# A change to a kernel

A Trainium2 kernel in raw Bass. Each change is traced through the code before it is run; then its result is given, and at the end why.

## The inputs

From the reference program:

~~~python
kernel_name = 'mk_macaron_d2_jaxref_r8_44bf91'
~~~

The reference program's inputs, by name, type and shape:

~~~text
L0_attn_x: float32 [8, 512, 128]
L0_attn_qkv_w: float32 [384, 128]
L0_attn_proj_w: float32 [128, 128]
L0_attn_alpha_log: float32 [16]
L0_attn_beta_log: float32 [16]
L0_ffn_router_w: float32 [8, 128]
L0_ffn_w1_all: float32 [8, 128, 128]
L0_ffn_w2_all: float32 [8, 128, 128]
L1_attn_in_proj_weight: float32 [384, 128]
L1_attn_in_proj_bias: float32 [384]
L1_attn_out_proj_weight: float32 [128, 128]
L1_attn_out_proj_bias: float32 [128]
L1_ffn_w_gate: float32 [352, 128]
L1_ffn_w_up: float32 [352, 128]
L1_ffn_w_down: float32 [128, 352]
~~~

## The kernel

This version passes the check below. Parts that the changes do not touch are left out, as marked.

~~~python
import concourse.bass as bass
import concourse.mybir as mybir
from contextlib import ExitStack
F32 = mybir.dt.float32
U32 = mybir.dt.uint32
ACT = mybir.ActivationFunctionType
ALU = mybir.AluOpType
AX = mybir.AxisListType.X
P = 128
B, T, C = 8, 512, 128
TPB = T // P
NT = B * TPB
GROUPS = B
# ... lines 14 to 25 left out
def ds(start, size):
    return bass.ds(start, size)
class Chain:
# ... lines 29 to 32 left out
    def add(self, ins):
        ins.then_inc(self.sem, 1)
        self.k += 1
        return self.k
    def need(self, k):
        self.eng.wait_ge(self.sem, self.base + k)
    def settle(self):
        self.need(self.k)
    def link(self, ins):
        self.add(ins)
        self.settle()
def macaron(nc, x, qkv_w, proj_w, alpha_log, beta_log, router_w, w1, w2,
            in_w, in_b, out_w, out_b, w_gate, w_up, w_down, out):
    with ExitStack() as ctx:
        def sb(name, shape, dt=F32):
            return ctx.enter_context(nc.sbuf_tensor(name, shape, dt))
        def sem(name):
            return ctx.enter_context(nc.semaphore(name))
        x_sb = sb("x_sb", [P, NT, C])
        ident = sb("ident", [P, P])
        causal = sb("causal", [P, CH])
        headsel = sb("headsel", [P, HQ])
        blockdiag = sb("blockdiag", [P, P])
# ... lines 56 to 62 stand in the diff
        rraw = sb("rraw", [E, C])
        fraw = sb("fraw", [P, 6 * P + FK])
        wT = sb("wT", [P, 8, P])
        rT = sb("rT", [P, E])
        w1_sb = sb("w1_sb", [P, E, P])
        w2_sb = sb("w2_sb", [P, E, C])
        gateT = sb("gateT", [P, FK])
# ... lines 70 to 76 stand in the diff
        meanvar = sb("meanvar", [P, 8, 2])
        vareps = sb("vareps", [P, 8])
        rstd = sb("rstd", [P, 8])
        negmean = sb("negmean", [P, 8])
        shift = sb("shift", [P, 8])
        xn = sb("xn", [P, 8, C])
        xnT = sb("xnT", [P, 8 * P])
        relu_h = sb("relu_h", [P, 2, T])
        sq_h = sb("sq_h", [P, 2, T])
        logits = sb("logits", [P, TPB, E])
        diff = sb("diff", [P, TPB, E, E])
        rank = sb("rank", [P, TPB, E])
        top = sb("top", [P, TPB])
        ex = sb("ex", [P, TPB, E])
        exs = sb("exs", [P, TPB, E])
        den = sb("den", [P, TPB])
        gates = sb("gates", [P, TPB, E])
        shared = sb("shared", [P, 12288])
        def part(start, n, pattern, **dims):
            return shared[:, start:start + n].rearrange(pattern, **dims)
        phi_q = sb("phi_q", [P, T])
        phi_k = sb("phi_k", [P, T])
        q_bd = part(0, 4096, "p (s h t) -> p s h t", s=2, h=HQ)
        k_tok = sb("k_tok", [P, TPB, C])
        v_tok = sb("v_tok", [P, 2, TPB, C])
# ... lines 102 to 105 left out
        qT = part(0, 1024, "p (b t) -> p b t", b=B)
        kT = part(1024, 1024, "p (b t) -> p b t", b=B)
        v_att = part(2048, 1024, "p (b f) -> p b f", b=B)
        sc = part(3072, 1024, "p (b a h) -> p b a h", b=B, a=B)
        prod = part(4096, 8192, "p (s a f) -> p s a f", s=B, a=B)
        turned = sb("turned", [P, B, P])
        red = sb("red", [P, B, H])
        rec = sb("rec", [P, B, H])
        ffn_work = sb("ffn_work", [P, 5 * TPB * FI + 2 * TPB * C + 128])
# ... lines 115 to 119 left out
        fq_x = fq_bufs("fq_x", 5 * TPB * FI, TPB * C)
# ... lines 121 to 125 left out
        def bank(k, *dims):
            n = 1
            for d in dims:
                n *= d
            v = ps[:, k, 0:n]
            if len(dims) == 2:
                v = v.rearrange("p (a b) -> p a b", a=dims[0])
            if len(dims) == 3:
                v = v.rearrange("p (a b c) -> p a b c", a=dims[0], b=dims[1])
            return v
        s_ident, s_const = sem("s_ident"), sem("s_const")
        s_x0, s_x, s_w, s_fw, s_w12 = sem("s_x0"), sem("s_x"), sem("s_w"), sem("s_fw"), sem("s_w12")
        s_head, s_par = sem("s_head"), sem("s_par")
        s_prep_pe, s_prep_act, s_prep_dve = sem("s_prep_pe"), sem("s_prep_act"), sem("s_prep_dve")
        s_fv, s_fm, s_fq = sem("s_fv"), sem("s_fm"), sem("s_fq")
        s_prep_pool, s_fraw0 = sem("s_prep_pool"), sem("s_fraw0")
        s_out = sem("s_out")
        s_passed_dve, s_passed_pe, s_passed_pool = sem("s_passed_dve"), sem("s_passed_pe"), sem("s_passed_pool")
        PHASES = ["moe_a", "linatt", "moe_b", "ffn_a", "att", "ffn_b"]
        NAMES = ["dve_chain", "pool_chain", "var_ready", "rstd_ready", "xn_ready",
                 "tr_done", "xnT_ready", "x_done"]
        MORE = {
            "moe": ["logits_done", "sub_ready", "exp_ready", "up_done", "relu_done", "sq_ready", "down_done",
                    "out_free"],
            "linatt": ["qk_done", "phi_ready", "qbd_ready", "qall_zero", "qall_ready", "kv_done", "ktok_ready",
                       "vtok_ready",
                       "state_done", "state_masked", "prefix_ready", "score_done", "probs_ready",
# ... lines 153 to 159 stand in the diff
        }
        S = {ph: {n: sem(f"{ph}_{n}") for n in NAMES + MORE[ph.split("_")[0]]} for ph in PHASES}
        wqkvT, projT, inT, woT = wT[:, 0:3, :], wT[:, 3, :], wT[:, 4:7, :], wT[:, 7, :]
        def tile_b(i, j):
# ... lines 164 to 169 stand in the diff
            return type(i) is not int or i < n
        def linatt_bodies(eng, body):
            body(0, 0)
            with eng.Fori(0, (GROUPS - 4) // 2) as pair:
                body(2 * pair + 1, 1)
                body(2 * pair + 2, 0)
            for i in range(GROUPS - 3, GROUPS):
                body(i, i % 2)
        block = ctx.enter_context(nc.Block())
        @block.sync
        def _(sp_q):
            sp_q.dma_start(x_sb[:, 0:TPB, :], x[0, :, :].rearrange("(c p) f -> p c f", p=P)).then_inc(s_x0, 16)
            sp_q.dma_start(rraw[:, :], router_w).then_inc(s_w, 16)
            sp_q.dma_start(wraw[:, 0:3, :], qkv_w.rearrange("(k p) f -> p k f", p=P)).then_inc(s_w, 16)
            sp_q.dma_start(wraw[:, 3, :], proj_w).then_inc(s_w, 16)
            sp_q.dma_start(wraw[:, 4:7, :], in_w.rearrange("(k p) f -> p k f", p=P)).then_inc(s_w, 16)
            sp_q.dma_start(wraw[:, 7, :], out_w).then_inc(s_w, 16)
            for b in range(1, B):
                sp_q.dma_start(x_sb[:, TPB * b:TPB * b + TPB, :],
                               x[b, :, :].rearrange("(c p) f -> p c f", p=P)).then_inc(s_x, 16)
# ... lines 190 to 197 left out
            with sp_q.Fori(0, GROUPS) as i:
                sp_q.wait_ge(last["x_done"], i + 1)
                sp_q.dma_start(out[ds(i, 1), :, :].rearrange("a (c p) f -> p (a c) f", p=P),
# ... lines 201 to 203 left out
        def _(pool):
            prep = Chain(pool, s_prep_pool)
            one = prep.link
            one(nc.gpsimd.memset(ident[:, :], 0.0))
            one(nc.gpsimd.memset(minus_half[:, :], -0.5))
            one(nc.gpsimd.affine_select(out=ident[:, :], in_=ident[:, :], compare_op=ALU.not_equal, fill=1.0,
                                        base=0, pattern=[[-1, P]], channel_multiplier=1))
            pool.sem_inc(s_ident, 1)
            nc.gpsimd.memset(fraw[:, :], 0.0).then_inc(s_fraw0, 1)
            def ln_group(s, i, n):
                pool.wait_ge(s["var_ready"], i + 1)
                pool.sem_inc(s_passed_pool, 1)
                nc.gpsimd.tensor_scalar(vareps[:, 0:n], meanvar[:, 0:n, 1], LN_EPS, None,
                                        ALU.add).then_inc(s["pool_chain"], 1)
                nc.gpsimd.tensor_scalar(negmean[:, 0:n], meanvar[:, 0:n, 0], -1.0, None,
                                        ALU.mult).then_inc(s["pool_chain"], 1)
                pool.wait_ge(s["pool_chain"], 3 * i + 2)
                nc.gpsimd.tensor_tensor(rstd[:, 0:n], vareps[:, 0:n], minus_half[:, 0:n],
                                        ALU.pow).then_inc(s["pool_chain"], 1)
                pool.wait_ge(s["pool_chain"], 3 * i + 3)
                nc.gpsimd.tensor_tensor(shift[:, 0:n], negmean[:, 0:n], rstd[:, 0:n],
                                        ALU.mult).then_inc(s["rstd_ready"], 1)
            ln_group(S["moe_a"], 0, TPB)
            one(nc.gpsimd.memset(blockdiag[:, :], 1.0))
            one(nc.gpsimd.memset(causal[:, :], 1.0))
# ... lines 229 to 235 stand in the diff
            one(nc.gpsimd.affine_select(out=tiebreak[:, :, :], in_=tiebreak[:, :, :], compare_op=ALU.is_ge, fill=0.5,
                                    base=0, pattern=[[-1, E], [1, E]], channel_multiplier=0))
            for c in range(NCH):
                v = causal[CH * c:CH * c + CH, :]
                one(nc.gpsimd.affine_select(out=v, in_=v, compare_op=ALU.is_ge, fill=0.0, base=0,
                                        pattern=[[1, CH]], channel_multiplier=-1))
                v = headsel[CH * c:CH * c + CH, :]
                one(nc.gpsimd.affine_select(out=v, in_=v, compare_op=ALU.is_ge, fill=0.0, base=0,
                                        pattern=[[-HD, HQ]], channel_multiplier=1))
            bd = blockdiag[:, :].rearrange("p (h d) -> p h d", d=HD)
            one(nc.gpsimd.affine_select(out=bd, in_=bd, compare_op=ALU.is_ge, fill=0.0, base=0,
                                    pattern=[[-HD, H], [0, HD]], channel_multiplier=1))
            one(nc.gpsimd.affine_select(out=bd, in_=bd, compare_op=ALU.is_ge, fill=0.0, base=HD - 1,
                                    pattern=[[HD, H], [0, HD]], channel_multiplier=-1))
            for c in range(NCH):
                v = headsel[CH * c:CH * c + CH, :]
                one(nc.gpsimd.affine_select(out=v, in_=v, compare_op=ALU.is_ge, fill=0.0, base=HD - 1,
                                        pattern=[[HD, HQ]], channel_multiplier=-1))
            pool.sem_inc(s_const, 1)
            def linatt_prefix(s, i, side):
                st = state[:, side, :, :, :].rearrange("p j c f -> p (j c) f")
                pool.wait_ge(s["state_masked"], 4 * i + 4)
                for k in range(1, TPB * NCH - 1):
                    nc.gpsimd.tensor_tensor(st[:, k, :], st[:, k, :], st[:, k - 1, :],
                                            ALU.add).then_inc(s["prefix_ready"], 1)
                    pool.wait_ge(s["prefix_ready"], i * (TPB * NCH - 2) + k)
            for ph in PHASES:
                s = S[ph]
                if ph == "linatt":
                    nc.gpsimd.memset(q_all, 0.0).then_inc(s["qall_zero"], 1)
                    ln_group(s, 0, TPB)
                    ln_group(s, 1, TPB)
                    linatt_prefix(s, 0, 0)
                    with pool.Fori(0, GROUPS // 2 - 1) as pair:
                        i = 2 * pair
                        ln_group(s, i + 2, TPB)
                        linatt_prefix(s, i + 1, 1)
                        ln_group(s, i + 3, TPB)
# ... lines 274 to 281 stand in the diff
        @block.scalar
        def _(act):
            act.dma_start(head_par[:, 0:1], alpha_log.rearrange("(h a) -> h a", a=1).to_broadcast([H, HD])
                          .rearrange("h (d a) -> h d a", a=1)).then_inc(s_head, 16)
            act.dma_start(head_par[:, 1:2], beta_log.rearrange("(h a) -> h a", a=1).to_broadcast([H, HD])
                          .rearrange("h (d a) -> h d a", a=1)).then_inc(s_head, 16)
            act.dma_start(w1_sb[:, :, :], w1.rearrange("e c f -> c e f")).then_inc(s_w12, 16)
            act.dma_start(w2_sb[:, :, :], w2.rearrange("e f c -> f e c")).then_inc(s_w12, 16)
# ... lines 290 to 296 stand in the diff
            nc.scalar.activation(sp[:, 1, :], sp[:, 0, :], ACT.Exp, scale=-1.0).then_inc(s_prep_act, 1)
            act.wait_ge(s_prep_act, 2)
            nc.scalar.activation(sp[:, 2, :], sp[:, 1, :], ACT.Ln, bias=1.0).then_inc(s_prep_act, 1)
            def magnitude(v, m):
                return nc.scalar.activation(m, v, ACT.Abs, scale=2.0 ** 22)
            act.wait_ge(s_prep_pe, 1)
            nc.scalar.activation(rT[:, :], bank(0, E), ACT.Copy).then_inc(s_prep_act, 1)
            act.wait_ge(s_prep_pe, 2)
            nc.scalar.activation(wT[:, 0:4, :], bank(1, 4, P), ACT.Copy).then_inc(s_prep_act, 1)
            act.wait_ge(s_prep_pe, 3)
            nc.scalar.activation(wT[:, 4:7, :].rearrange("p a (h d) -> p a h d", d=HD),
                                 bank(2, 3 * P).rearrange("p (h a d) -> p a h d", a=3, d=HD), ACT.Copy)
            nc.scalar.activation(wT[:, 7, :], bank(2, 4, P)[:, 3, :], ACT.Copy).then_inc(s_prep_act, 1)
            def fp4_weights_out():
                act.wait_ge(s_prep_pe, 4)
                nc.scalar.activation(gateT[:, :], bank(3, FK), ACT.Copy).then_inc(s_prep_act, 1)
                act.wait_ge(s_prep_pe, 5)
                nc.scalar.activation(upT[:, :], bank(4, FK), ACT.Copy).then_inc(s_prep_act, 1)
                act.wait_ge(s_prep_pe, 6)
                nc.scalar.activation(downT[:, :, :], bank(5, 3, P), ACT.Copy).then_inc(s_prep_act, 1)
                act.wait_ge(s_const, 1)
                nc.scalar.activation(headcols[:, H:2 * H], blockdiag[:, :].rearrange("p (h d) -> p h d", d=HD)[:, :, 0],
                                     ACT.Copy).then_inc(s_prep_act, 1)
            def normalise(s, i, n, tile, begin=0, into=0):
# ... lines 321 to 324 left out
                if n != TPB // 2:
                    a.then_inc(s["xn_ready"], 1)
# ... lines 327 to 329 left out
            def moe(s, nxt, first):
# ... lines 331 to 333 left out
                def body(i, more, side):
                    for e in range(E):
# ... lines 336 to 352 left out
                        if e == 6 and not more and first:
                            evac_xnT(nxt, 0)
                if first:
                    normalise(s, 0, TPB, tile_b)
                    evac_xnT(s, 0)
                with act.Fori(0, GROUPS // 2 - 1) as pair:
# ... lines 359 to 363 left out
            def linatt(s, nxt):
                def front(i, side):
                    act.wait_ge(s["kv_done"], 2 * i + 2)
                    nc.scalar.activation(v_tok[:, side, :, :], bank(0, TPB, C), ACT.Copy).then_inc(s["vtok_ready"], 1)
# ... lines 368 to 397 left out
            def att(s):
# ... lines 399 to 419 left out
                def scores_half(i, k):
                    act.wait_ge(s["score_done"], 2 * i + k + 1)
                    nc.scalar.activation(turned[:, 4 * k:4 * k + 4, :], bank(6 + k, 4, P),
                                         ACT.Copy).then_inc(s["scT_ready"], 1)
                def ctx_half(i, k):
                    act.wait_ge(s["ctx_done"], B * i + 4 * k + 4 + B)
                    nc.scalar.activation(turned[:, 4 * k:4 * k + 4, :], bank(6 + k, 4, P), ACT.Identity,
                                         bias=in_b_col[:, 2:3]).then_inc(s["ctxT_ready"], 1)
                def ahead(i):
                    act.wait_ge(s["tr_done"], 2 * i)
                    normalise(s, i, B, tile_t)
# ... lines 431 to 445 left out
                act.wait_ge(s_par, 64)
                normalise(s, 0, B, tile_t)
# ... lines 448 to 452 left out
                with act.Fori(0, TPB - 2) as i:
# ... lines 454 to 456 left out
            def ffn(s, first):
# ... lines 458 to 490 left out
                if not first:
# ... lines 492 to 499 left out
                with act.Fori(0, GROUPS - 2) as i:
# ... lines 501 to 503 left out
            moe(S["moe_a"], S["linatt"], True)
            linatt(S["linatt"], S["moe_b"])
            moe(S["moe_b"], S["ffn_a"], False)
            fp4_weights_out()
            ffn(S["ffn_a"], True)
            att(S["att"])
            ffn(S["ffn_b"], False)
        @block.vector
        def _(dve):
# ... lines 513 to 515 left out
            class Fp4:
# ... lines 517 to 523 left out
                def wide(self, a):
                    return a.unsqueeze(2).to_broadcast([P, self.nblk, BLK])
                def largest(self):
                    self.t = self.ch.add(nc.vector.tensor_reduce(self.mx, self.src3, AX, ALU.max,
                                                                 apply_absolute_value=True))
                def scales(self):
                    self.ch.need(self.t)
                    self.ch.add(nc.vector.tensor_scalar(self.sl, self.mx, -1.0 / 6.0, -1e-12, ALU.mult, ALU.min))
                    self.t = self.ch.add(nc.vector.tensor_scalar(self.rs, self.mx, (1.0 + 2.0 ** -22) / 6.0, 1e-12,
                                                                 ALU.mult, ALU.max))
                def inverse(self):
                    self.ch.need(self.t)
                    self.t = self.ch.add(nc.vector.reciprocal(self.rs, self.rs))
# ... lines 537 to 540 left out
                def snap(self):
                    dve.wait_ge(self.sized, self.nth)
                    self.t = self.ch.add(nc.vector.scalar_tensor_tensor(self.v, self.m, MAGIC, self.v, ALU.max, ALU.add))
                def unbias(self):
                    self.ch.need(self.t)
                    self.t = self.ch.add(nc.vector.scalar_tensor_tensor(self.v, self.m, MAGIC, self.v, ALU.max,
# ... lines 547 to 551 left out
            prep.add(nc.vector.tensor_scalar(sp[:, 3, :], head_par[:, :], 0.0, None, ALU.max))
            w4 = Fp4(prep, fq_h, fraw[:, :], blocks(fraw[:, :]), blocks(fraw[:, :]), s_fv, s_fm, 1, s_fq)
            def denominator_base():
                dve.wait_ge(s_prep_act, 3)
                prep.link(nc.vector.tensor_tensor(sp[:, 4, :], sp[:, 3, :], sp[:, 2, :], ALU.add))
                prep.link(nc.vector.tensor_scalar(sp[:, 5, :], sp[:, 4, :], 1e-6, None, ALU.add))
# ... lines 558 to 560 left out
            def denominator_part(k):
                tokens = slice(P * k, P * k + P)
                prep.link(nc.vector.reciprocal(pos[:, tokens], pos[:, tokens]))
                for hh in range(HQ):
                    prep.add(nc.vector.tensor_scalar(rden[:, hh, tokens], pos[:, tokens], headsel[:, hh:hh + 1], None,
                                                     ALU.mult))
            def ln_sums(ch, i, tiles, tile):
                for j in tiles:
                    ch.add(nc.vector.bn_stats(stats[:, j, :], tile(i, j)))
            def ln_moments(s, ch, n):
                ch.settle()
                dve.sem_inc(s_passed_dve, 1)
                for j in range(n):
                    ch.add(nc.vector.bn_aggr(meanvar[:, j, :], stats[:, j, :]))
                ch.settle()
                dve.sem_inc(s["var_ready"], 1)
# ... lines 577 to 579 left out
            def moe(s, nxt, first):
                ch = Chain(dve, s["dve_chain"])
                def gating(i, between):
                    tb = tiebreak[:, :, :].rearrange("p a b -> p (a b)").unsqueeze(1).to_broadcast([P, TPB, E * E])
                    df = diff[:, :, :, :].rearrange("p j a b -> p j (a b)")
                    dve.wait_ge(s["logits_done"], i + 1)
                    copied = ch.add(nc.vector.tensor_copy(logits[:, :, :], bank(1, TPB, E)))
                    between(0)
                    ch.need(copied)
                    ch.add(nc.vector.tensor_reduce(top[:, :], logits[:, :, :], AX, ALU.max))
                    for j in range(TPB):
                        l = logits[:, j, :]
                        compared = ch.add(nc.vector.tensor_tensor(diff[:, j, :, :], l.unsqueeze(1).to_broadcast([P, E, E]),
                                                                  l.unsqueeze(2).to_broadcast([P, E, E]), ALU.subtract))
                    between(1)
                    ch.need(compared)
                    nc.vector.tensor_tensor(ex[:, :, :], logits[:, :, :],
                                            top[:, :].unsqueeze(2).to_broadcast([P, TPB, E]),
                                            ALU.subtract).then_inc(s["sub_ready"], 1)
                    lifted = ch.add(nc.vector.scalar_tensor_tensor(df, df, TIE, tb, ALU.mult, ALU.add))
                    between(2)
                    ch.need(lifted)
                    ahead = ch.add(nc.vector.tensor_scalar(df, df, 0.0, None, ALU.is_gt))
                    between(3)
                    ch.need(ahead)
                    ch.link(nc.vector.tensor_reduce(rank[:, :, :], diff[:, :, :, :], AX, ALU.add))
                def gating_end(i):
# ... lines 607 to 609 left out
                    ch.link(nc.vector.tensor_reduce(den[:, :], ex[:, :, :], AX, ALU.add))
                    ch.link(nc.vector.reciprocal(den[:, :], den[:, :]))
                    ch.link(nc.vector.scalar_tensor_tensor(gates[:, :, :], ex[:, :, :], 0.5,
                                                           den[:, :].unsqueeze(2).to_broadcast([P, TPB, E]),
                                                           ALU.mult, ALU.mult))
                def body(i, more, ahead):
                    gating_end(i)
                    def accumulate(e, j):
                        if j == 0:
                            dve.wait_ge(s["down_done"], i * E + e + 3)
                            dve.wait_ge(s["out_free"], i * E + e + 4)
                        t = nc.vector.scalar_tensor_tensor(tile_b(i, j), bank(4 + e % 4, TPB, C)[:, j, :],
                                                           gates[:, j, e:e + 1], tile_b(i, j), ALU.mult, ALU.add)
                        if j == TPB - 1:
                            t.then_inc(s["out_free"], 1)
                    for e in range(E):
# ... lines 626 to 630 left out
                        if e == 5 and more:
                            dve.wait_ge(s["xn_ready"], i + 2)
# ... lines 633 to 636 left out
                        if e == 5 and not more:
                            dve.wait_ge(nxt["xn_ready"], 1)
                            ln_stats(nxt, ch, 1, TPB, tile_b)
                        if not first and more and not ahead:
# ... lines 641 to 646 left out
                dve.sem_inc(s["out_free"], 4)
                if first:
                    dve.wait_ge(s_x0, 16)
                    ln_stats(s, ch, 0, TPB, tile_b)
                    dve.wait_ge(s_x, 16 * (B - 1))
                    dve.wait_ge(s["xn_ready"], 1)
# ... lines 653 to 656 left out
                with dve.Fori(0, GROUPS - 2) as i:
                    ch.start(i * PER["moe"] + pre)
                    body(i, True, True)
                    assert ch.k == PER["moe"], ("moe", ch.k)
                ch.start((GROUPS - 2) * PER["moe"] + pre)
                body(GROUPS - 2, True, False)
                body(GROUPS - 1, False, False)
                dve.wait_ge(s["out_free"], GROUPS * E + 4)
            def linatt(s, nxt):
                ch = Chain(dve, s["dve_chain"])
                bd = blockdiag[:, :].unsqueeze(1).to_broadcast([P, TPB, P])
                def features(i):
                    dve.wait_ge(s["qk_done"], 2 * i + 1)
                    nc.vector.tensor_scalar(phi_k[:, :], bank(2, T), 0.0, ATT_EPS, ALU.max, ALU.add).then_inc(s["phi_ready"], 1)
                    dve.wait_ge(s["kv_done"], 2 * i + 1)
                    nc.vector.tensor_scalar(k_tok[:, :, :], bank(3, TPB, C), 0.0, ATT_EPS, ALU.max,
                                            ALU.add).then_inc(s["ktok_ready"], 1)
                    dve.wait_ge(s["qk_done"], 2 * i + 2)
                    nc.vector.tensor_scalar(phi_q[:, :], bank(1, T), 0.0, ATT_EPS, ALU.max, ALU.add).then_inc(s["phi_ready"], 1)
# ... lines 676 to 686 left out
                def scores(i, j, side):
                    dve.wait_ge(s["score_done"], TPB * i + j + 1)
                    nc.vector.tensor_tensor(probs[:, side, j, :, :], bank(4 + j % 2, H, CH),
                                            causal[:, :].unsqueeze(1).to_broadcast([P, H, CH]),
                                            ALU.mult).then_inc(s["probs_ready"], 1)
                def pick(i, c):
# ... lines 693 to 697 left out
                    nc.vector.tensor_reduce(attT[:, :, :].rearrange("p j (c n) -> p j c n", c=NCH)[:, :, c, :],
                                            picked[:, c % 2, :, :, :].rearrange("p j h n -> p j n h"),
                                            AX, ALU.add).then_inc(s["attT_ready"], 1)
                def residual(i):
                    dve.wait_ge(s["proj_done"], i + 1)
                    nc.vector.tensor_tensor(group_b(i), bank(2, TPB, C), group_b(i), ALU.add).then_inc(s["x_done"], 1)
                def body(i, side):
                    if known_below(i, GROUPS - 1):
                        ch.start(i * PER["linatt"] + pre)
                    if known_below(i, GROUPS - 2):
                        dve.wait_ge(s["xn_ready"], i + 2)
                        ln_stats(s, ch, i + 2, TPB, tile_b)
                        assert ch.k == PER["linatt"], ("linatt", ch.k)
                    elif i == GROUPS - 2:
                        dve.wait_ge(s["xn_ready"], GROUPS)
# ... lines 713 to 748 left out
                prep.settle()
                pre = ch.k
                linatt_bodies(dve, body)
                dve.wait_ge(nxt["xn_ready"], 1)
# ... lines 753 to 755 left out
            def att(s, nxt):
                ch = Chain(dve, s["dve_chain"])
                def qk(i, b):
                    if b in (0, 4):
                        dve.wait_ge(s["lin_ready"], 6 * i + 3 + b // 4)
                    dve.wait_ge(s["ctx_done"], B * i + b + 1)
                    nc.vector.tensor_tensor(prod[:, b, :, :], kT[:, :, :],
                                            qT[:, b, :].unsqueeze(1).to_broadcast([P, B, P]),
                                            ALU.mult).then_inc(s["qk_ready"], 1)
                def less_max(i, k):
                    dve.wait_ge(s["sc_turned"], 2 * i + k + 1)
                    scores = bank(4 + k, 4, B, H)
                    ch.link(nc.vector.tensor_reduce(red[:, 4 * k:4 * k + 4, :], scores.rearrange("p b a h -> p b h a"),
                                                    AX, ALU.max))
                    nc.vector.tensor_tensor(sc[:, 4 * k:4 * k + 4, :, :], scores,
                                            red[:, 4 * k:4 * k + 4, :].unsqueeze(2).to_broadcast([P, 4, B, H]),
                                            ALU.subtract).then_inc(s["sub_ready"], 1)
                def normal(i, k):
                    dve.wait_ge(s["exp_ready"], 2 * i + k + 1)
                    half, r = sc[:, 4 * k:4 * k + 4, :, :], rec[:, 4 * k:4 * k + 4, :]
                    ch.link(nc.vector.tensor_reduce(r, half.rearrange("p b a h -> p b h a"), AX, ALU.add))
                    ch.link(nc.vector.reciprocal(r, r))
                    ch.link(nc.vector.tensor_tensor(half, half, r.unsqueeze(2).to_broadcast([P, 4, B, H]), ALU.mult))
                def pv(i, b):
                    if b == 0:
                        dve.wait_ge(s["lin_ready"], 6 * i + 6)
                    dve.wait_ge(s["score_done"], 2 * i + b // 4 + 1)
                    nc.vector.tensor_tensor(prod[:, b, :, :].rearrange("p a (h d) -> p a h d", h=H),
                                            v_att[:, :, :].rearrange("p a (h d) -> p a h d", h=H),
                                            sc[:, b, :, :].unsqueeze(3).to_broadcast([P, B, H, HD]),
# ... lines 786 to 796 stand in the diff
                        dve.wait_ge(s["xn_ready"], i + 2)
                        ln_stats(s, ch, i + 2, B, tile_t)
                    normal(i, 0)
                    for b in range(4):
                        pv(i, b)
                    less_max(i, 1)
                    normal(i, 1)
                    for b in range(4, B):
                        pv(i, b)
                    if more:
                        for b in range(B):
# ... lines 808 to 813 stand in the diff
                ln_sums(ch, 0, [B - 1], tile_t)
                ln_moments(s, ch, B)
                ln_sums(ch, 1, range(B), tile_t)
                dve.wait_ge(s["xn_ready"], 1)
                ln_moments(s, ch, B)
                for b in range(B):
                    qk(0, b)
                pre = ch.k
                with dve.Fori(0, TPB - 2) as i:
                    ch.start(i * PER["att"] + pre)
                    body(i, True, True)
                    assert ch.k == PER["att"], ("att", ch.k)
# ... lines 826 to 831 stand in the diff
                def residual(i):
                    dve.wait_ge(s["down_done"], i * TPB + TPB)
                    nc.vector.scalar_tensor_tensor(group_b(i), bank(7, TPB, C), 0.5, group_b(i),
                                                   ALU.mult, ALU.add).then_inc(s["x_done"], 1)
                def x_stream(i):
                    start = TPB if type(i) is int and i == 1 else 0
                    xflat = xn[:, start:start + TPB, :].rearrange("p j f -> p (j f)")
                    return Fp4(ch, fq_x, xflat, blocks(xflat), blocks(xflat), s["x_divided"], s["x_sized"], i + 1,
                               s["xq_ready"])
                def x_alone(i):
                    dve.wait_ge(s["xn_ready"], i + 1)
                    x4 = x_stream(i)
                    x4.largest()
                    x4.scales()
                    x4.inverse()
                    x4.divide()
                    x4.snap()
                    x4.unbias()
                    x4.rescale()
                def body(i, ahead, behind):
                    if ahead:
# ... lines 853 to 866 left out
                    if ahead:
                        dve.wait_ge(s["xn_ready"], i + 3)
# ... lines 869 to 881 left out
                if not first:
                    dve.wait_ge(s["xn_ready"], 1)
# ... lines 884 to 890 left out
                with dve.Fori(1, GROUPS - 2) as i:
                    ch.start((i - 1) * PER["ffn"] + pre)
                    body(i, True, True)
                    assert ch.k == PER["ffn"], ("ffn", ch.k)
                pre += (GROUPS - 3) * PER["ffn"]
# ... lines 896 to 898 left out
                if first:
                    dve.wait_ge(s["x_done"], GROUPS - 1)
                    ln_sums(ch, 0, range(B - 1), tile_t)
                residual(GROUPS - 1)
                dve.wait_ge(s["x_done"], GROUPS)
            moe(S["moe_a"], S["linatt"], True)
            linatt(S["linatt"], S["moe_b"])
            moe(S["moe_b"], S["ffn_a"], False)
            ffn(S["ffn_a"], True)
            att(S["att"], S["ffn_b"])
            ffn(S["ffn_b"], False)
        @block.tensor
        def _(pe):
# ... lines 912 to 920 left out
            def fp4_weights_turned():
                pe.wait_ge(s_fq, 1)
                pe.wait_ge(S["moe_b"]["out_free"], 4 + E * (GROUPS - 1) + 6)
# ... lines 924 to 929 left out
            def mm(o, a, b, start=True, stop=True, **kw):
                return nc.tensor.matmul(o, a, b, start=start, stop=stop, **kw)
            def tok(j):
                return xnT[:, P * j:P * j + P]
            def transposes(s, i):
                pe.wait_ge(s["xn_ready"], i + 1)
# ... lines 936 to 938 left out
            def moe(s, nxt, first):
                def router(i, side):
                    pe.wait_ge(s["xnT_ready"], i + 1)
                    for j in range(TPB):
                        t = mm(bank(1, TPB, E)[:, j, :], tok(TPB * side + j), rT[:, :])
                    t.then_inc(s["logits_done"], 1)
                def up(i, e, side):
                    if e >= 2:
                        pe.wait_ge(s["relu_done"], i * E + e - 1)
                    mm(bank(2 + e % 2, T), w1_sb[:, e, :], xnT[:, T * side:T * side + T]).then_inc(s["up_done"], 1)
                def down(i, e):
                    pe.wait_ge(s["sq_ready"], i * E + e + 1)
                    pe.wait_ge(s["out_free"], i * E + e + 1)
                    for j in range(TPB):
                        t = mm(bank(4 + e % 4, TPB, C)[:, j, :], sq_h[:, e % 2, P * j:P * j + P], w2_sb[:, e, :])
                    t.then_inc(s["down_done"], 1)
                def body(i, more, side):
                    for e in range(E):
# ... lines 957 to 966 left out
                        if e == 5 and not more and first:
                            transposes(nxt, 0)
                pe.sem_inc(s["down_done"], 2)
                if first:
                    transposes(s, 0)
                else:
                    pe.wait_ge(S["linatt"]["x_done"], GROUPS)
                router(0, 0)
                up(0, 0, 0)
                with pe.Fori(0, GROUPS // 2 - 1) as pair:
# ... lines 977 to 981 left out
            def linatt(s, nxt):
                def project_in(i):
                    pe.wait_ge(s["xnT_ready"], i + 1)
                    mm(bank(2, T), wqkvT[:, 1, :], xnT[:, 0:T]).then_inc(s["qk_done"], 1)
                    for a, k in ((1, 3), (2, 0)):
                        for j in range(TPB):
                            t = mm(bank(k, TPB, C)[:, j, :], tok(j), wqkvT[:, a, :])
                        t.then_inc(s["kv_done"], 1)
                    mm(bank(1, T), wqkvT[:, 0, :], xnT[:, 0:T]).then_inc(s["qk_done"], 1)
                def states(i, half, side):
# ... lines 992 to 998 left out
                    for j in range(TPB):
                        for c in (2 * half, 2 * half + 1):
                            r = slice(CH * c, CH * c + CH)
                            t = mm(bank(4 + c % 2, TPB, P)[:, j, :], k_tok[r, j, :], v_tok[r, side, j, :],
                                   tile_position=(CH * c, 0))
                    t.then_inc(s["state_done"], 1)
                def scores(i):
                    pe.wait_ge(s["phi_ready"], 2 * i + 2)
                    pe.wait_ge(s["qall_ready"], HQ * i + HQ)
                    for j in range(TPB):
# ... lines 1009 to 1012 left out
                        pe.sem_inc(s_passed_pe, 1)
                        for c in range(NCH):
                            cols = slice(P * j + CH * c, P * j + CH * c + CH)
                            t = mm(bank(4 + j % 2, H, CH)[CH * c:CH * c + CH, :, :], phi_k[:, cols],
                                   q_all[:, :, cols], tile_position=(0, CH * c))
                        t.then_inc(s["score_done"], 1)
                def attend(i, half, side):
                    if half == 0:
                        pe.wait_ge(s["probs_ready"], HQ * i + HQ)
                        pe.wait_ge(s["prefix_ready"], (TPB * NCH - 2) * i + TPB * NCH - 2)
                        pe.sem_inc(s_passed_pe, 1)
                    for c in (2 * half, 2 * half + 1):
                        if half == 1:
                            pe.wait_ge(s["att_used"], NCH * i + c - 1)
                        first = 1 if c == 0 else 0
                        for j in range(first, TPB):
                            pj, pc = divmod(NCH * j + c - 1, NCH)
                            mm(bank(6 + c % 2, TPB, P)[:, j, :], state[:, side, pj, pc, :],
                               q_bd[:, side, :, P * j + CH * c:P * j + CH * c + CH],
                               start=j == first, stop=True, skip_group_check=True)
                    for j in range(TPB):
                        for c in (2 * half, 2 * half + 1):
                            r = slice(CH * c, CH * c + CH)
                            for g in range(HQ):
                                t = mm(bank(6 + c % 2, TPB, P)[CH * g:CH * g + CH, j, :],
# ... lines 1038 to 1041 left out
                def project_out(i):
# ... lines 1043 to 1045 left out
                    for j in range(TPB):
                        t = mm(bank(2, TPB, C)[:, j, :], attT[:, j, :], projT)
                    t.then_inc(s["proj_done"], 1)
# ... lines 1049 to 1073 left out
            def att(s):
                def transposes_b(i):
                    pe.wait_ge(s["xn_ready"], i + 1)
                    if type(i) is not int:
                        pe.wait_ge(s["out_free"], 2 * i)
# ... lines 1079 to 1085 left out
                def make_qk(i):
                    for n in range(4):
# ... lines 1088 to 1090 left out
                        mm(bank(2 + n % 2, T), inT[:, 1 - n // 2, :],
                           xnT[:, T * (n % 2):T * (n % 2) + T]).then_inc(s["lin_done"], 1)
                def make_v(i):
                    for n in range(4, 6):
                        slot(i, n)
                        for j in range(4):
                            t = mm(bank(2 + n % 2, 4, C)[:, j, :], tok(4 * (n % 2) + j), inT[:, 2, :])
                        t.then_inc(s["lin_done"], 1)
                def score(i, k):
                    pe.wait_ge(s["qk_ready"], B * i + 4 * k + 4)
                    for odd in range(2):
                        sel = headcols[:, H - H * odd:3 * H - H * odd]
                        for pair in range(4):
                            r = slice(CH * pair, CH * pair + CH)
                            t = mm(bank(6 + k, 4, P)[r, :, :], sel, prod[:, 4 * k:4 * k + 4, 2 * pair + odd, :],
                                   start=odd == 0, stop=odd == 1, tile_position=(0, CH * pair))
                    t.then_inc(s["score_done"], 1)
                def turn(i, k):
                    pe.wait_ge(s["scT_ready"], 2 * i + k + 1)
                    for j in range(4):
                        t = nc.tensor.transpose(bank(4 + k, 4, P)[:, j, :], turned[:, 4 * k + j, :], ident[:, :])
                    t.then_inc(s["sc_turned"], 1)
                def context(i, b):
                    pe.wait_ge(s["pv_ready"], B * i + b + 1)
                    for a in range(B):
                        t = mm(bank(6 + b // 4, 4, P)[:, b % 4, :], prod[:, b, a, :], ident[:, :],
                               start=a == 0, stop=a == B - 1)
                    t.then_inc(s["ctx_done"], 1)
# ... lines 1119 to 1127 stand in the diff
                    turn(i, 0)
                    score(i, 1)
                    if more:
                        transposes_b(i + 1)
                    turn(i, 1)
                    if more:
                        make_qk(i + 1)
                    for b in range(B):
                        context(i, b)
                    if more:
                        make_v(i + 1)
                    project_out(i, 0)
                    project_out(i, 1)
                pe.wait_ge(s_par, 64)
                pe.sem_inc(s["ctx_done"], B)
                transposes_b(0)
                make_qk(0)
                make_v(0)
                with pe.Fori(0, TPB - 1) as i:
                    body(i, True)
                body(TPB - 1, False)
            def ffn(s, first):
                def gate_up(i):
                    pe.wait_ge(s["xnT_ready"], i + 1)
                    for j in range(TPB):
                        if j >= 2:
                            pe.wait_ge(s["silu_ready"], i * TPB + j - 1)
                        mm(bank(1 + j % 2, FI), tok(j), gateT[:, 0:FI]).then_inc(s["gate_done"], 1)
                        if j >= 2:
                            pe.wait_ge(s["up_ready"], i * TPB + j - 1)
                        mm(bank(3 + j % 2, FI), tok(j), upT[:, 0:FI]).then_inc(s["up_done"], 1)
# ... lines 1159 to 1162 left out
                def down(i, j):
                    pe.wait_ge(s["hT_ready"], i * TPB + j + 1)
                    for k in range(3):
                        t = mm(bank(7, TPB, C)[:, j, :], hqT[:, j % 2, k, :], downT[:, k, :], start=k == 0, stop=k == 2)
# ... lines 1167 to 1176 left out
                    if ahead:
                        x_transposes(i + 2)
                    pe.wait_ge(s["hq_ready"], i + 1)
                    hidden_transposes(i, 0)
                    hidden_transposes(i, 1)
                    for j in range(TPB):
                        down(i, j)
                        if j + 2 < TPB:
                            hidden_transposes(i, j + 2)
                x_transposes(0)
                gate_up(0)
                x_transposes(1)
                with pe.Fori(0, GROUPS - 2) as i:
                    body(i, True, False)
                body(GROUPS - 2, False, False)
                body(GROUPS - 1, False, True)
            moe(S["moe_a"], S["linatt"], True)
            linatt(S["linatt"], S["moe_b"])
            moe(S["moe_b"], S["ffn_a"], False)
            fp4_weights_turned()
# ... lines 1197 to 1203 stand in the diff
def kernel(**inputs):
    import numpy as _np
    import concourse.bacc as _bacc
    from concourse import mybir as _mybir
    from concourse.bass_utils import run_bass_kernel_spmd as _run
    nc = _bacc.Bacc("TRN2", target_bir_lowering=False, num_devices=1)
    arrays, args = {}, []
    for name in _INS:
        a = _np.ascontiguousarray(inputs[name])
        arrays[f"in_{name}_dram"] = a
        args.append(nc.dram_tensor(f"in_{name}_dram", a.shape, _mybir.dt.from_np(a.dtype), kind="ExternalInput").ap())
    out = nc.dram_tensor("out_0_dram", (B, T, C), F32, kind="ExternalOutput").ap()
    macaron(nc, *args, out)
    r = _run(nc, [arrays], core_ids=[0])
    return r.results[0]["out_0_dram"]
~~~

## The check

Each version is built for the chip and then run in the instruction-level simulator with its race detector on. The run must end, and the outputs must be finite and agree with the reference within bounds. A version can fail by a data race, a semaphore race, a deadlock, NaN or inf, wrong values, a read of memory that it has not written, or a refusal by the build. The simulator fills memory that was never written with NaN and refuses most reads of bytes that still belong to an earlier tile.

## Change 1, to the kernel above

~~~diff
--- before.py
+++ after.py
@@ -56,7 +56,6 @@
         headcols = sb("headcols", [P, 3 * H])
         tiebreak = sb("tiebreak", [P, E, E])
         minus_half = sb("minus_half", [P, 8])
-        ones_row = sb("ones_row", [1, P])
         pos = sb("pos", [P, T])
         rden = sb("rden", [P, HQ, T])
         wraw = sb("wraw", [P, 8, P])
@@ -70,7 +69,7 @@
         upT = sb("upT", [P, FK])
         downT = sb("downT", [P, 3, P])
         in_b_col = sb("in_b_col", [P, 3])
-        out_b_row = sb("out_b_row", [1, C])
+        out_b_all = sb("out_b_all", [P, C])
         head_par = sb("head_par", [P, 2])
         sp = sb("sp", [P, 8, 2])
         stats = sb("stats", [P, 8, 6])
@@ -153,7 +152,7 @@
                        "att_done", "att_used", "attT_ready", "proj_done"],
             "att": ["lin_done", "lin_ready", "qk_ready", "score_done", "scT_ready", "sc_turned", "sub_ready",
                     "exp_ready", "pv_ready",
-                    "ctx_done", "ctxT_ready", "proj_done", "out_free"],
+                    "ctx_done", "ctxT_ready", "proj_done", "out_free", "bias_added"],
             "ffn": ["gate_done", "up_done", "silu_ready", "up_ready", "hid_done", "xq_ready",
                     "h_divided", "h_sized", "x_divided", "x_sized", "hq_ready",
                     "htr_done", "hT_ready", "down_done"],
@@ -164,6 +163,9 @@
             return x_sb[:, ds(i * TPB + j, 1), :].rearrange("p a f -> p (a f)")
         def group_b(i):
             return x_sb[:, ds(i * TPB, TPB), :]
+        x_by_slot = x_sb[:, :, :].rearrange("p (b i) f -> p i b f", i=TPB)
+        def slots_t(i, first, n):
+            return x_by_slot[:, ds(i, 1), first:first + n, :].rearrange("p a b f -> p (a b) f")
         def tile_t(i, b):
             return x_sb[:, ds(i + TPB * b, 1), :].rearrange("p a f -> p (a f)")
         def known_below(i, n):
@@ -229,7 +231,6 @@
             one(nc.gpsimd.memset(headsel[:, :], 1.0))
             one(nc.gpsimd.memset(tiebreak[:, :, :], -0.5))
             one(nc.gpsimd.memset(headcols[:, :], 0.0))
-            one(nc.gpsimd.memset(ones_row[:, :], 1.0))
             one(nc.gpsimd.memset(hq[:, :, FI:FK], 0.0))
             one(nc.gpsimd.iota(pos[:, :], pattern=[[1, T]], base=1, channel_multiplier=0,
                            allow_small_or_imprecise_dtypes=True))
@@ -274,8 +275,19 @@
                         linatt_prefix(s, i + 2, 0)
                     linatt_prefix(s, GROUPS - 1, 1)
                 elif ph == "att":
-                    with pool.Fori(0, TPB) as i:
-                        ln_group(s, i, B)
+                    def add_bias(i):
+                        pool.wait_ge(s["xn_ready"], i + 1)
+                        nc.gpsimd.tensor_tensor(slots_t(i, 0, B), slots_t(i, 0, B),
+                                                out_b_all[:, :].unsqueeze(1).to_broadcast([P, B, C]),
+                                                ALU.add).then_inc(s["bias_added"], 1)
+                    pool.wait_ge(s_par, 64)
+                    ln_group(s, 0, B)
+                    ln_group(s, 1, B)
+                    with pool.Fori(0, TPB - 2) as i:
+                        add_bias(i)
+                        ln_group(s, i + 2, B)
+                    add_bias(TPB - 2)
+                    add_bias(TPB - 1)
                 else:
                     with pool.Fori(1 if ph == "moe_a" else 0, GROUPS) as i:
                         ln_group(s, i, TPB)
@@ -290,7 +302,7 @@
             for a in range(3):
                 act.dma_start(in_b_col[:, a:a + 1], in_b.rearrange("(h a d o) -> h a d o", a=3, d=HD, o=1)[:, a, :, :]
                               ).then_inc(s_par, 16)
-            act.dma_start(out_b_row[:, :], out_b.rearrange("(a f) -> a f", a=1)).then_inc(s_par, 16)
+            act.dma_start(out_b_all[:, :], out_b.rearrange("(a f) -> a f", a=1).to_broadcast([P, C])).then_inc(s_par, 16)
             act.wait_ge(s_head, 32)
             nc.scalar.activation(sp[:, 0, :], head_par[:, :], ACT.Abs).then_inc(s_prep_act, 1)
             act.wait_ge(s_prep_act, 1)
@@ -786,11 +798,9 @@
                                             ALU.mult).then_inc(s["pv_ready"], 1)
                 def residual(i, k):
                     dve.wait_ge(s["proj_done"], 2 * i + k + 1)
-                    for j in range(4):
-                        ch.add(nc.vector.tensor_tensor(tile_t(i, 4 * k + j), bank(k, 4, C)[:, j, :],
-                                                       tile_t(i, 4 * k + j), ALU.add))
-                    ch.settle()
-                    dve.sem_inc(s["out_free"], 1)
+                    dve.wait_ge(s["bias_added"], i + 1)
+                    nc.vector.tensor_tensor(slots_t(i, 4 * k, 4), bank(k, 4, C), slots_t(i, 4 * k, 4),
+                                            ALU.add).then_inc(s["out_free"], 1)
                 def body(i, more, ahead2):
                     less_max(i, 0)
                     if ahead2:
@@ -808,6 +818,7 @@
                             qk(i + 1, b)
                     residual(i, 0)
                     if not more:
+                        dve.wait_ge(s["out_free"], 2 * TPB + 1)
                         ln_stats(nxt, ch, 0, TPB, tile_b)
                     residual(i, 1)
                 dve.sem_inc(s["out_free"], 2)
@@ -826,6 +837,7 @@
                 ch.start((TPB - 2) * PER["att"] + pre)
                 body(TPB - 2, True, False)
                 body(TPB - 1, False, False)
+                dve.wait_ge(s["out_free"], 2 * TPB + 2)
             def ffn(s, first):
                 ch = Chain(dve, s["dve_chain"])
                 hflat = hid[:, :, :].rearrange("p j f -> p (j f)")
@@ -1119,9 +1131,7 @@
                 def project_out(i, k):
                     pe.wait_ge(s["ctxT_ready"], 2 * i + k + 1)
                     for j in range(4):
-                        o = bank(k, 4, C)[:, j, :]
-                        mm(o, ones_row[:, :], out_b_row[:, :], stop=False)
-                        t = mm(o, turned[:, 4 * k + j, :], woT, start=False)
+                        t = mm(bank(k, 4, C)[:, j, :], turned[:, 4 * k + j, :], woT)
                     t.then_inc(s["proj_done"], 1)
                 def body(i, more):
                     score(i, 0)
@@ -1197,7 +1207,7 @@
             ffn(S["ffn_a"], True)
             att(S["att"])
             ffn(S["ffn_b"], False)
-PER = {"moe": 21, "linatt": 8, "att": 32, "ffn": 20}
+PER = {"moe": 21, "linatt": 8, "att": 24, "ffn": 20}
 _INS = ['L0_attn_x', 'L0_attn_qkv_w', 'L0_attn_proj_w', 'L0_attn_alpha_log', 'L0_attn_beta_log',
         'L0_ffn_router_w', 'L0_ffn_w1_all', 'L0_ffn_w2_all', 'L1_attn_in_proj_weight', 'L1_attn_in_proj_bias',
         'L1_attn_out_proj_weight', 'L1_attn_out_proj_bias', 'L1_ffn_w_gate', 'L1_ffn_w_up', 'L1_ffn_w_down']
~~~

### Trace

1. Hunks in order.
   - `ones_row` is removed.
   - `out_b_row` [1,C] becomes `out_b_all` [P,C].
   - Semaphore `bias_added` is added for att.
   - `x_by_slot` and `slots_t` are new views of `x_sb`.
   - The Pool memset of `ones_row` is removed.
   - Pool att gets `add_bias` (reads `out_b_all`, reads and writes `x_sb`), a wait on `s_par`, and an unrolled order around `Fori(0, TPB - 2)`.
   - The ACT-queue DMA of `out_b` broadcasts to P rows.
   - DVE att `residual` becomes one tensor_tensor on bank k, incrementing `out_free` itself.
   - DVE waits are added: `out_free` at 2*TPB+1 and 2*TPB+2.
   - PE `project_out` drops the bias matmul; banks 0 and 1.
   - `PER["att"]` goes from 32 to 24.

2. Space and names. `out_b_row` and `out_b_all` both take 512 bytes per partition, and removing `ones_row` frees 512. Each printed use of the old names goes with the diff. One semaphore is added; the lists show well under the 256 the Trainium skill gives per core.

3. The DMA. `out_b.rearrange("(a f) -> a f", a=1).to_broadcast([P, C])` repeats the source only. The Trainium skill's DMA page allows a source to repeat. The destination names each element once, over 128 partitions. Three `in_b_col` DMAs and this one give 4*16 = 64 on `s_par`, and Pool waits for exactly 64 before its first `add_bias`. Only the full count is awaited, so `out_b_all` has landed.

4. The view. `x_sb` is [P,32,128]. Splitting `(b i)` with i=4 gives element steps i:128, b:512, f:1. `slots_t(i, first, n)` selects tiles i+4*(first..first+n-1), the same set as `tile_t(i, b)` at `i + TPB * b`. Merging `(a b)` joins a of size 1 with b of step 512, so the meaning is [P,n,128]. Can the rearrange merge them when a's step (128) is not n*512? With a single value of a, no address depends on its step. The printed lines do not show how the builder treats that case; a small build risk stays open.

5. Operand legality. Pool takes SBUF only: `x_sb` and `out_b_all` as [P,8,128], the second with a step-0 dim. DVE takes one PSUM input, `bank(k, 4, C)` as [P,4,128], plus SBUF, and writes fp32 to SBUF. Neither breaks the rules on PSUM access.

6. Is anything still reading slot i when `add_bias(i)` writes it? DVE `bn_stats` on slot i is settled before `var_ready`, which Pool itself awaits in `ln_group(i)`. ACT `normalise(s, i, B, tile_t)` reads slot i; n is 8, not TPB//2 = 2, so `a.then_inc(s["xn_ready"], 1)` runs, and Pool waits for i+1. ACT is strict FIFO and the increment sits on `a`; the exact loop in 321-324 is left out. DVE meanwhile reads slot i+2 in body i, a disjoint set. Earlier ffn_a writes come before att's `var_ready`, since ffn ends with `dve.wait_ge(s["x_done"], GROUPS)`.

7. Pool order against DVE and ACT, TPB=4.
   - Start: `ln_group(0)` needs var_ready 1, from the first `ln_moments`. `ln_group(1)` needs 2, which DVE gives after xn_ready 1; ACT's `normalise(0)` needs only rstd 1.
   - Trip 0: `add_bias(0)` needs xn_ready 1, already met. `ln_group(2)` needs var_ready 3, produced early in DVE body 0, before `residual(0, 0)`.
   - Trip 1: `add_bias(1)` needs xn_ready 2, which DVE body 0 also awaited before its stats. `ln_group(3)` needs var_ready 4, from body 1 before its residuals.
   - Tail: `add_bias(2)` needs xn_ready 3, which body 1 awaited; `add_bias(3)` needs 4, from `normalise(3)` after rstd 4.

   PE `transposes_b(3)` in body 2 waits on xn_ready 4 before `project_out(2)`. Does a cycle run through `out_free`? `transposes_b(i + 1)` in body i needs 2i+2 = 2 initial plus the residuals of 0..i-1. Those need bias_added up to i, from Pool steps whose own needs (xn_ready up to i and var_ready up to i+1) arise earlier. No cycle.

8. `ln_group` counts. In the loop its index is i+2, taking values 2 and 3; `pool_chain` goes to 3*i+2 and 3*i+3. With three chain increments on each of the four calls in order 0,1,2,3, the counts agree. `add_bias` adds nothing to `pool_chain`. Overwriting `rstd` and `shift` for group i+2 follows var_ready i+3, which DVE gives only after xn_ready i+2.

9. DVE residual. `bias_added` i+1 is one increment per Pool instruction, so the write has landed before DVE reads slot i. Bank k is written by `project_out`, whose last matmul raises `proj_done`; the skill says matmuls complete in program order, so all four columns are there.

10. Chain count for a loop body: less_max(0) 1, ln_stats over 8 tiles 8+8 = 16, normal(0) 3, less_max(1) 1, normal(1) 3. Sum 24. The removed residual adds were 8, and 32-8 = 24, so the assert holds and `ch.start(i * PER["att"] + pre)` keeps its base.

11. What did the removed `settle` protect? Residual no longer settles; `out_free` now rises on completion of the instruction that reads bank k and writes the slots. PE's wait 2*i in `transposes_b` has the same arithmetic: 2 first, then one per half. All increments come from DVE, two halves in queue order, so a value names a definite half. `sem_inc` of 2 precedes them all.

12. Bank reuse in the last body, which has no `transposes_b`: `project_out(3, k)` overwrites banks 0 and 1 that `residual(2, k)` reads. It waits `ctxT_ready`, which follows `ctx_done`, which follows `pv_ready` for i=3 from DVE instructions after `residual(2)`. Is `residual(2)` complete when those increments fire? Before `pv(3, 0)`, DVE has run linked ops in `less_max` and `normal`, and the VectorE queue is strict FIFO with no reordering. The skill says a next op may start only when the pipe empties unless it is not held, so overlap is limited to the tail of an instruction. Several settled round trips lie between. That orders the bank on any real schedule.

13. Reads of x after att. `ln_stats(nxt, ch, 0, TPB, tile_b)` reads batch 0, slots 0..3, written by the k=0 halves. The added wait is 9 = 2 + 6 + 1, exactly through `residual(3, 0)`. Without it the stats would follow an unsettled write; with it they are ordered. `residual(3, 1)` then writes batches 4..7, disjoint from batch 0. At the end `out_free` 10 covers both halves, so ffn_b's DVE work starts after. ACT's `normalise(0)` of ffn_b follows `rstd_ready` via that `var_ready`. PE's ffn_b transposes consume quantised x, which DVE makes after the wait at 10, so banks 0 and 1 are free.

14. `project_out` in PE. Each `mm` now uses default start and stop over its own 128 columns of one bank. `start` clears the bits of the whole bank but not data, and no column is accumulated twice, so the four columns survive. K is 128 from `turned` and `woT`.

15. Values. The result is (x+b)+proj instead of x+(b+proj), both fp32, added once per tile: `add_bias` runs for i = 0,1 in the loop and 2,3 after, each over all 8 batches. The normalised input is read before the bias. Later fp4 rounding could flip on a last-bit difference, but only near ties.

16. Weighing. No certain fault is found. The riskiest access is Pool's in-place write of `x_sb`, closed by `pool.wait_ge(s["xn_ready"], i + 1)` before it and `dve.wait_ge(s["bias_added"], i + 1)` after it. Remaining doubts are the size-1 merge in `slots_t` and the left-out lines of `normalise`. The forecast is a pass.

Verdict before the run: it passes the check (chance of passing: 88 in 100).

### Result

The version passed the check. It also gave the right result on a Trainium2 chip.

## Why change 1 passed

A near version failed with a data race:

~~~text
RaceCondition: Single-core race (core 0)
READ(x_sb) without proper synchronization with prior op WRITE(x_sb) which is DVE instruction #1521, but this READ is only synchronized with DVE instructions through #1520.
Prior Instruction I-3964 : DVE TensorTensor wait:S[att_bias_added]>=4 out=[dt.float32@x_sb_set+384:[[4096, 128], [512, 4], [1, 128]]] in=[dt.float32@ps_set:[[4096, 128], [1, 512]], dt.float32@x_sb_set+384:[[4096, 128], [512, 4], [1, 128]]] op=AluOpType.add  update:S[att_out_free]++1
Current Instruction I-3968 : DVE BNStats out=[dt.float32@stats_set+18:[[48, 128], [1, 6]]] in=[dt.float32@x_sb_set+384:[[4096, 128], [1, 128]]]  update:S[att_dve_chain]++1
~~~

From that version to this one:

~~~diff
--- before.py
+++ after.py
@@ -819,4 +819,5 @@
                     residual(i, 0)
                     if not more:
+                        dve.wait_ge(s["out_free"], 2 * TPB + 1)
                         ln_stats(nxt, ch, 0, TPB, tile_b)
                     residual(i, 1)
@@ -837,4 +838,5 @@
                 body(TPB - 2, True, False)
                 body(TPB - 1, False, False)
+                dve.wait_ge(s["out_free"], 2 * TPB + 2)
             def ffn(s, first):
                 ch = Chain(dve, s["dve_chain"])
~~~

The easiest place to break is the handover from att to ffn_b on the Vector queue. The old `residual` ended in `ch.settle()`, so its writes were complete before the queue went on. The new one only does `.then_inc(s["out_free"], 1)`, and the next instructions are the `bn_stats` of `ln_stats(nxt, ch, 0, TPB, tile_b)`.

`dve.wait_ge(s["out_free"], 2 * TPB + 1)` restores the order: 9 is 2 initial increments, 6 from the residuals of i = 0 to 2, and 1 from `residual(3, 0)`.

The near version lacks that line. Its message names the pair: I-3964, waiting on `att_bias_added` 4, writes `x_sb_set+384` with step 512 and count 4, which is `residual(3, 0)`. I-3968 reads `x_sb_set+384` into `stats_set+18`, which is the statistics of tile 3 (384 = 3*128, 18 = 3*6). The reader is synchronised only through #1520, one short of #1521.

The rule comes from the message: queue order on the Vector engine alone does not count as synchronisation between a write and a later read of the same bytes. The Trainium skill's Vector page agrees that the DRAIN does not make a same-engine read-after-write safe, but says that one intervening Vector op removes the stale read. Three `bn_stats` likely stand between here; the near version on a chip is not run.

The trace in hindsight. Step 13 decided it: it recounted 9 and said that without the wait "the stats would follow an unsettled write", which is the message's pair. Step 11 had asked what the removed `settle` protected.

The counts hold: 24 in step 10, 64 in step 3, and the `var_ready` and `xn_ready` values of step 7. Step 10's 16 for `ln_stats` rests on its left-out body, step 6 on `normalise` lines, and step 13's account of ffn_b's quantised x partly on left-out lines.

The result settles step 4's open build risk: the view builds, and the message prints `[[4096, 128], [512, 4], [1, 128]]`. It also settles step 15's rounding doubt for the inputs checked.

To carry over. When several chained Vector writes that ended in a settle become one instruction with its own semaphore, look for the next Vector read of the same bytes and recount a wait on that semaphore before it, the initial increments included.
